# A change to a kernel

A Trainium2 kernel in raw Bass. Each change is traced through the code before it is run; then its result is given, and at the end why.

## The inputs

From the reference program:

~~~python
kernel_name = 'mk_adj_preln_d2_adj_r2_24ec30'
~~~

The reference program's inputs, by name, type and shape:

~~~text
x: float32 [8192, 64]
adj: float32 [8192, 8192]
L0_gnn_t: float32 [1]
L0_gnn_B: float32 [64, 64]
L0_gnn_W1: float32 [65, 128]
L0_gnn_b1: float32 [128]
L0_gnn_W2: float32 [128, 64]
L0_gnn_b2: float32 [64]
L1_gnn_W: float32 [64, 64]
L1_gnn_att_self: float32 [8, 8]
L1_gnn_att_neigh: float32 [8, 8]
L1_gnn_bias: float32 [8, 8]
~~~

## The kernel

This version passes the check below. Parts that the changes do not touch are left out, as marked.

~~~python
from contextlib import ExitStack
# ... lines 2 to 7 stand in the diff
ACT = mybir.ActivationFunctionType
AX = mybir.AxisListType
P = 128
N = 8192
D = 64
HID = 128
HEADS, HD = 8, 8
NB = N // P
W = 512
S = N // W
TB = W // P
CB = 8
# ... lines 20 to 25 stand in the diff
SLOPE = 0.2
MASK = 1e10
LEAD = 505.0
# ... lines 29 to 36 stand in the diff
        def sb(name, shape, dt=F32):
            return ctx.enter_context(nc.sbuf_tensor(name, shape, dt))
        def pb(name, shape, dt=F32):
# ... lines 40 to 57 stand in the diff
        acc_tq = sb("acc_tq", [P, TB, D + 1])
# ... lines 59 to 61 left out
        h1_t = sb("h1_t", [P, W // 2])
        h_strip = sb("h_strip", [P, W // 2])
# ... lines 64 to 67 left out
        ident = sb("ident", [P, P])
        b_t_twice = sb("b_t_twice", [P, D])
        b_t_diag = sb("b_t_diag", [P, 2 * D])
        w1_sb = sb("w1_sb", [P, 2 * HID])
# ... lines 72 to 83 left out
        node = sb("node", [P, NB], I32)
        runmax = sb("runmax", [P, W])
        top_cls = sb("top_cls", [P, TB, 8])
# ... lines 87 to 95 stand in the diff
        agg = sb("agg", [P, TB * D])
        agg_pre = sb("agg_pre", [P, TB * D])
# ... lines 98 to 103 left out
        late_top = sb("late_top", [P, SLOTS])
        late_int = sb("late_int", [P, SLOTS], U32)
        late_s = sb("late_s", [P, SLOTS], U32)
        late_at = sb("late_at", [P, SLOTS])
# ... lines 108 to 114 stand in the diff
        ps_hid = pb("ps_hid", [P, W])
        ps_acc = pb("ps_acc", [P, TB, 2 * D])
        ps_xb = pb("ps_xb", [P, TB, D])
        ps_turn = pb("ps_turn", [P, W])
        ps_feat = pb("ps_feat", [P, TB, FA])
# ... lines 120 to 134 left out
        pro_norm = sem("pro_norm")
        pro_turned = sem("pro_turned")
# ... lines 137 to 145 stand in the diff
        strip_h_done = sem("strip_h_done")
        acc_copied = sem("acc_copied")
        rows_copied = sem("rows_copied")
# ... lines 149 to 156 left out
        h1_t_done = sem("h1_t_done")
        feat_ready = sem("feat_ready")
        feat_done = sem("feat_done")
# ... lines 160 to 169 left out
        cls_row_done = sem("cls_row_done")
        cand_in = sem("cand_in")
        cand_top = sem("cand_top")
        cand_done = sem("cand_done")
        top_kept = sem("top_kept")
        best_done = sem("best_done")
        got = [sem(f"got{w}") for w in range(len(WINDOWS) + 1)]
        late_chain = sem("late_chain")
        late_ready = sem("late_ready")
# ... lines 179 to 184 stand in the diff
        out_done = sem("out_done")
        stored = sem("stored")
        sp_past = sem("sp_past")
        pool_past = sem("pool_past")
        dve_past = sem("dve_past")
        pe_past = sem("pe_past")
        act_past = sem("act_past")
        gen_turned = sem("gen_turned")
        gen_copied = sem("gen_copied")
        gen_neigh_stored = sem("gen_neigh_stored")
        gen_row_in = sem("gen_row_in")
        gen_neigh_in = sem("gen_neigh_in")
        gen_chain = sem("gen_chain")
# ... lines 198 to 206 left out
        x_by_p = x.rearrange("(p b) d -> p b d", b=NB)
        x_by_q = x.rearrange("(s q k) d -> q s (k d)", q=P, k=TB)
# ... lines 209 to 221 stand in the diff
        @block.sync
        def _(sp):
            def load_x(k, b0, b1_):
                sp.dma_start(x_pb[:, b0:b1_, :], x_by_p[:, b0:b1_, :]).then_inc(x_in[k], 16)
            load_x(0, 0, 2 * CB)
            sp.dma_start(slot(0), adj_t[0]).then_inc(chunk_in[0], 16)
            load_x(1, 2 * CB, NB)
            for n in range(1, RING):
# ... lines 230 to 241 stand in the diff
                    load(s, c)
            sp.dma_start(out_by_q[:, S - 1, :], x_pb[:, 0:TB, :].rearrange("q k d -> q (k d)")).then_inc(stored, 16)
            sp.wait_ge(got[len(WINDOWS) - 1], 16 * (LATE - EARLY))
            sp.wait_ge(agg_last_ready, 2)
            sp.dma_start(agg_by_q[:, S - 1, :], agg_last[:, :, :].rearrange("q k d -> q (k d)")).then_inc(agg_last_stored, 16)
            def store(n, t0, t1):
                sp.wait_ge(out_done, n + 1)
                sp.dma_start(out_by_q[:, t0 // TB:t1 // TB, :],
                             gathered[:, t0:t1, :].rearrange("q (s k) d -> q s (k d)", k=TB)).then_inc(stored, 16)
            store(0, 0, EARLY)
            store(1, EARLY, LATE)
            sp.wait_ge(late_out, 16 * SLOTS)
            store(2, LATE, NB)
            sp.wait_ge(stored, 16 * 4)
            sp.wait_ge(flag_done, 1)
# ... lines 257 to 263 stand in the diff
                with sp.Fori(0, S) as s:
                    for k in range(TB):
                        ib = s * TB + k
                        sp.wait_ge(gen_head, s * (TB * HEADS) + (k * HEADS + 1))
# ... lines 268 to 282 left out
        def _(pool):
# ... lines 284 to 329 left out
            def store_agg(s):
                pool.wait_ge(agg_ready, s + 1)
                pool.dma_start(agg_by_q[:, bass.ds(s, 1), :].rearrange("q a f -> q (a f)"), agg[:, :]).then_inc(agg_stored, 16)
            def fetch_candidates(s):
# ... lines 334 to 343 stand in the diff
                        out=gathered[:, t, :], out_offset=None, in_=agg_dram,
                        in_offset=bass.IndirectOffsetOnAxis(ap=best[:, t:t + 1], axis=0),
# ... lines 346 to 366 left out
            for k in range(SLOTS):
                pool.indirect_dma_start(
                    out=late_agg[:, k, :], out_offset=None, in_=agg_dram,
                    in_offset=bass.IndirectOffsetOnAxis(ap=late_from[:, k:k + 1], axis=0),
# ... lines 371 to 387 left out
        def _(act):
# ... lines 389 to 395 left out
            def deviation(g):
                act.wait_ge(pro_var, g + 1)
                act.activation(pstat[:, 3, g * CB:(g + 1) * CB], pstat[:, 2, g * CB:(g + 1) * CB], ACT.Sqrt,
# ... lines 399 to 413 stand in the diff
                act.copy(w_ext[half, k * FA + D:(k + 1) * FA], ps_feat[half, 0, 0:2 * HEADS]).then_inc(w_ext_done, 1)
            def tanh(s):
                act.wait_ge(hid_ready, s + 1)
# ... lines 417 to 425 stand in the diff
                else:
                    act.wait_ge(agg_stored, s * 16)
# ... lines 428 to 463 stand in the diff
            general = act.value_load(flag[0:1, 0:1], min_val=0, max_val=1)
# ... lines 465 to 471 stand in the diff
            def constants():
# ... lines 473 to 501 left out
            def normalise(g):
                b = slice(g * CB, (g + 1) * CB)
                dve.wait_ge(pro_std, g + 1)
                dve.reciprocal(pstat[:, 4, b], pstat[:, 3, b]).then_inc(pro_recip, 1)
# ... lines 506 to 532 stand in the diff
                dve.wait_ge(runmax_turned, s + 1)
                dve.sem_inc(dve_past, 1)
                for k in range(TB):
                    dve.max(top_cls[:, k, :], ps_turn[:, k * P:(k + 1) * P]).then_inc(cls_top, 1)
                dve.wait_ge(cls_top, s * TB + TB)
                dve.sem_inc(dve_past, 1)
# ... lines 539 to 551 stand in the diff
                dve.wait_ge(cand_top, s * TB + TB)
# ... lines 553 to 563 stand in the diff
                dve.wait_ge(acc_tq_done, s + 1)
                dve.tensor_tensor(tmp[:, :, :], ps_xb[:, :, :],
                                  acc_tq[:, :, D:D + 1].to_broadcast([P, TB, D]), ALU.mult).then_inc(chain, 1)
                dve.wait_ge(chain, c0 + 1)
                dve.tensor_tensor(tmp[:, :, :], acc_tq[:, :, 0:D], tmp[:, :, :], ALU.subtract).then_inc(chain, 1)
                dve.wait_ge(chain, c0 + 2)
                dve.wait_ge(x_b2_done, s + 1)
                dve.tensor_tensor(x1, x1, tmp[:, :, :], ALU.add).then_inc(x1_done, 1)
                dve.wait_ge(x1_done, s + 1)
                dve.sem_inc(dve_past, 1)
                dve.tensor_reduce(stat[:, 0, :], x1, AX.X, ALU.add).then_inc(chain, 1)
                dve.wait_ge(chain, c0 + 3)
                dve.tensor_scalar(stat[:, 1, :], stat[:, 0, :], -1.0 / D, None, ALU.mult).then_inc(chain, 1)
                dve.wait_ge(chain, c0 + 4)
                dve.tensor_tensor(cen[:, :, :], x1, wide(stat[:, 1, :], TB), ALU.add).then_inc(chain, 1)
                dve.wait_ge(chain, c0 + 5)
                dve.tensor_tensor(tmp[:, :, :], cen[:, :, :], cen[:, :, :], ALU.mult).then_inc(chain, 1)
                dve.wait_ge(chain, c0 + 6)
                dve.tensor_reduce(stat[:, 2, :], tmp[:, :, :], AX.X, ALU.add).then_inc(var_done, 1)
            def scale_h1(s):
                dve.wait_ge(std_done, s + 1)
                dve.reciprocal(rstd[:, :], stat[:, 3, :]).then_inc(h1_done, 1)
                dve.wait_ge(h1_done, 2 * s + 1)
# ... lines 587 to 607 stand in the diff
                if g < NC:
# ... lines 609 to 621 stand in the diff
            add_bias(S - 2)
            search_classes(S - 1)
            residual(S - 1)
            scale_h1(S - 1)
# ... lines 626 to 658 left out
            for w in range(len(WINDOWS) - 1):
                dve.wait_ge(got[w], 16 * TB * (WINDOWS[w][2] - WINDOWS[w][1]))
            add_x1(0, EARLY)
            search_candidates(S - 1)
# ... lines 663 to 676 stand in the diff
            dve.wait_ge(end_chain, 6)
            dve.scalar_tensor_tensor(good[:, 5:6], good[:, 4:5], float(SLOTS), good[:, 2:3], ALU.is_le, ALU.mult)\
                .then_inc(end_chain, 1)
            dve.wait_ge(end_chain, 7)
# ... lines 681 to 683 left out
            dve.tensor_scalar(flag[:, :], ps_hid[0:1, 0:1], P - 0.5, None, ALU.is_lt).then_inc(flag_done, 1)
            dve.wait_ge(got[len(WINDOWS)], 16 * (NB - LATE))
            add_x1(LATE, NB)
# ... lines 687 to 696 stand in the diff
                dve.sem_inc(gen_head, 1)
                with dve.Fori(0, NB) as ib:
                    dve.wait_ge(gen_row_in, ib * 16 + 16)
                    dve.tensor_scalar(row, row, -1.0, MASK, ALU.add, ALU.mult).then_inc(gen_mask, 1)
                    with dve.Fori(0, HEADS) as h:
# ... lines 702 to 708 stand in the diff
                        dve.scalar_tensor_tensor(sc, sc, SLOPE, sc, ALU.mult, ALU.max).then_inc(gen_chain, 1)
                        dve.wait_ge(gen_chain, c0 + 3)
                        dve.wait_ge(gen_mask, ib * 2 + 1)
                        dve.tensor_tensor(sc, sc, row, ALU.add).then_inc(gen_chain, 1)
                        dve.wait_ge(gen_chain, c0 + 4)
                        dve.tensor_reduce(gap[:, 0, 0:1], sc, AX.X, ALU.max).then_inc(gen_chain, 1)
                        dve.wait_ge(gen_chain, c0 + 5)
# ... lines 716 to 722 stand in the diff
                        dve.wait_ge(gen_chain, c0 + 6)
                        dve.wait_ge(gen_sum, n + 1)
                        dve.tensor_scalar(cen[:, 0:1, :].rearrange("q a d -> q (a d)")[:, bass.ds(h * HD, HD)],
                                          ps_hid[:, 0:HD], gap[:, 3, 1:2], None, ALU.mult).then_inc(gen_chain, 1)
# ... lines 727 to 730 left out
                    dve.scalar_tensor_tensor(tmp[:, 0, :], h1[:, 0, :], 0.0,
                                             x_tq[:, bass.ds(ib, 1), :].rearrange("q a d -> q (a d)"),
                                             ALU.max, ALU.add).then_inc(gen_out, 1)
# ... lines 734 to 744 stand in the diff
            def products(c):
                for b in range(CB):
                    at = (b % 2) * D
                    last = pe.matmul(acc[0][at:at + D, :], x_pb[:, c * CB + b, :], slot(c)[:, b * W:(b + 1) * W],
                                     start=(c == 0 and b < 2), stop=(c == NC - 1 and b >= CB - 2))
                return last
            def sums(c):
                for b in range(CB):
                    at = (b % 4) * QUAD
# ... lines 754 to 761 stand in the diff
                last.then_inc(hid_ready, 1)
            def turn_sums(s):
                pe.wait_ge(rows_copied, s + 1)
                pe.wait_ge(acc_copied, s + 1)
                pe.wait_ge(hid_done, s + 1)
                halves = [(k, slice(half, half + D), slice(k * P + half, k * P + half + D))
# ... lines 768 to 770 left out
                for k in range(TB):
                    for _, to, at in halves[2 * k:2 * k + 2]:
                        pe.matmul(ps_acc[to, k, 0:D], acc_sb[:, at], b_t_twice[:, :], start=True, stop=False)
                    for _, to, at in halves[2 * k:2 * k + 2]:
                        pe.matmul(ps_acc[to, k, 0:D], hidden[:, at], w2_sb[:, :], start=False, stop=True)
                for m in range(2):
                    last = pe.matmul(ps_xb[:, :, :].rearrange("q (h m) d -> q m h d", m=2)[:, m],
                                     h_strip[:, m * P:(m + 1) * P], b_t_diag[:, :], start=True, stop=True)
                last.then_inc(acc_turned, 1)
            def turn_maxima(s):
                pe.wait_ge(runmax_done, s + 1)
                for k in range(TB):
                    last = pe.transpose(ps_turn[:, k * P:(k + 1) * P], runmax[:, k * P:(k + 1) * P], ident[:, :])
                last.then_inc(runmax_turned, 1)
            def turn_h1(s, bank):
                pe.wait_ge(h1_done, 2 * s + 2)
                pe.sem_inc(pe_past, 1)
                for m in range(2):
                    last = pe.transpose(bank[:, m * P:(m + 1) * P],
                                        h1[:, 2 * m:2 * m + 2, :].rearrange("q t d -> q (t d)"), ident[:, :])
                last.then_inc(h1_turned, 1)
            def features(s):
                pe.wait_ge(h1_t_done, s + 1)
                for m in range(2):
                    last = pe.matmul(ps_feat[:, 2 * m:2 * m + 2, :].rearrange("q t f -> q (t f)"),
# ... lines 796 to 839 stand in the diff
            pe.wait_ge(dve_const, 2)
            for k in range(2):
                last = pe.matmul(ps_feat[k * D:(k + 1) * D, 0, 0:2 * HEADS], w_gat_t_sb[:, :], att_diag[:, :],
                                 start=True, stop=True)
            last.then_inc(w_ext_ready, 1)
# ... lines 845 to 850 stand in the diff
            turn_sums(S - 1)
            turn_h1(S - 1, ps_hid)
            features(S - 1)
# ... lines 854 to 857 left out
            with pe.If(general != 0):
                for g in range(NB // 4):
                    if g >= 2:
# ... lines 861 to 875 stand in the diff
                        pe.wait_ge(gen_exp, n + 1)
                        turn(0)
                        for g in range(NB // 4):
                            if g + 1 < NB // 4:
                                turn(g + 1)
                            pe.wait_ge(gen_p_copied, n * (NB // 4) + g + 1)
# ... lines 882 to 889 stand in the diff
# ... lines 890 to 900 left out
        "adj_t": tiles.reshape(S * NC, P, CB * W),
# ... lines 902 to 921 left out
~~~

## The check

Each version is built for the chip and then run in the instruction-level simulator with its race detector on. The run must end, and the outputs must be finite and agree with the reference within bounds. A version can fail by a data race, a semaphore race, a deadlock, NaN or inf, wrong values, a read of memory that it has not written, or a refusal by the build. The simulator fills memory that was never written with NaN and refuses most reads of bytes that still belong to an earlier tile. The race detector takes semaphore waits and drains, with what follows from them, as order. Queue order serves between TensorE's matmuls and transposes, except in the row-tile case below; on another engine it does not order a compute instruction's write after an earlier compute instruction's read, whatever the distance. It also counts as data races, when nothing orders them, two engines on one PSUM bank and 32-partition quadrant, reads included; two matmuls from different row tiles of one tiling mode into one bank and quadrant; and two Pool instructions in which different Q7 cores both read or both write the same 16 partitions, the cores being counted from each operand's start partition. A wait on an engine's compute instruction covers its earlier compute instructions. Most reads of SBUF or PSUM bytes last written under another tensor's name are refused, padding included.

## Change 1, to the kernel above

~~~diff
--- before.py
+++ after.py
@@ -2,6 +2,7 @@
 import concourse.bass as bass
 from concourse import mybir
 F32 = mybir.dt.float32
+F16 = mybir.dt.float16
 I32 = mybir.dt.int32
 U32 = mybir.dt.uint32
 ALU = mybir.AluOpType
@@ -20,6 +21,12 @@
 NC = NB // CB
 RING = 4
 HALF = CB * W // 2
+PAIRED = (0, 1, 2, 5, 6, 7)
+NPAIR = len(PAIRED)
+PBUF = 2
+CLS = 2
+ROUND = 2.0 ** -10
+FLOOR = 2.0 ** -14
 QUAD = 32
 FA = D + 2 * HEADS
 EPS = 1e-5
@@ -29,8 +36,8 @@
 HALF_SCORE = 50.0
 SLOTS = 8
 SPAN = 8192
-WINDOWS = ((11, 0, 3), (12, 3, 7), (13, 7, 11), (14, 11, 14), (15, 14, 15))
-EARLY = 14 * TB
+WINDOWS = ((11, 0, 3), (12, 3, 6), (13, 6, 9), (14, 9, 12), (15, 12, 15))
+EARLY = 12 * TB
 LATE = 15 * TB
 def build(nc, x, adj, adj_t, w1, w1_t, b1, t_in, w2, b2, b_t, w_gat, w_gat_t, att_self, att_neigh, bias, out):
     with ExitStack() as ctx:
@@ -40,18 +47,22 @@
             return ctx.enter_context(nc.psum_tensor(name, shape, dt))
         def sem(name):
             return ctx.enter_context(nc.semaphore(name))
+        raw_dram = nc.dram_tensor("raw_dram", (P, NB * D), F32, kind="Internal").ap()
         agg_dram = nc.dram_tensor("agg_dram", (N, D), F32, kind="Internal").ap()
         neigh_dram = nc.dram_tensor("neigh_dram", (HEADS, N), F32, kind="Internal").ap()
         ring = sb("ring", [P, RING * CB * W])
         gathered = sb("gathered", [P, NB, D])
         ones_cols = sb("ones_cols", [P, QUAD])
-        h_t = sb("h_t", [P, N])
+        h_t = sb("h_t", [P, N // 2])
         x_pb = sb("x_pb", [P, NB, D])
         x_tq = sb("x_tq", [P, NB, D])
-        feats = sb("feats", [P, NB * FA])
-        max_lo = sb("max_lo", [P, HALF])
-        max_hi = sb("max_hi", [P, HALF])
-        cand = sb("cand", [P, TB, NB])
+        scores = sb("scores", [P, NB * 2 * HEADS])
+        feat_stage = sb("feat_stage", [P, TB * D])
+        work = sb("work", [P, 5 * HALF])
+        pairs = [work[:, i * HALF:(i + 1) * HALF] for i in range(PBUF)]
+        half_chunk = [work[:, (2 + i) * HALF:(3 + i) * HALF].bitcast(F16) for i in range(2)]
+        half_max = work[:, 4 * HALF:5 * HALF].bitcast(F16)
+        cand = sb("cand", [P, TB, CLS * NB])
         hidden = sb("hidden", [HID, W])
         acc_sb = sb("acc_sb", [P, W])
         row_sb = sb("row_sb", [P, W])
@@ -87,9 +98,12 @@
         idx_cls = sb("idx_cls", [P, TB, 8], U32)
         top_cand = sb("top_cand", [P, TB, 8])
         idx_cand = sb("idx_cand", [P, TB, 8], U32)
-        cls_row = sb("cls_row", [P, TB], U32)
-        first = sb("first", [P, NB])
-        second = sb("second", [P, NB])
+        cls_row = sb("cls_row", [P, TB, CLS], U32)
+        cls_step = sb("cls_step", [P, TB])
+        at_second = sb("at_second", [P, TB])
+        in_class = sb("in_class", [P, TB])
+        lead = sb("lead", [P, NB, 2])
+        third = sb("third", [P, NB])
         best = sb("best", [P, NB], U32)
         gap = sb("gap", [P, 4, NB])
         good = sb("good", [P, 6])
@@ -108,7 +122,7 @@
         late_k = sb("late_k", [P, SLOTS], U32)
         late_from = sb("late_from", [P, SLOTS], U32)
         late_row = sb("late_row", [P, SLOTS], U32)
-        late_agg = max_hi[:, 0:SLOTS * D].rearrange("q (k d) -> q k d", d=D)
+        late_agg = work[:, 0:SLOTS * D].rearrange("q (k d) -> q k d", d=D)
         flag = sb("flag", [1, 1], I32)
         acc = [pb(f"acc{i}", [P, W]) for i in range(2)]
         row_sums = pb("row_sums", [P, W])
@@ -137,9 +151,16 @@
         pro_h = sem("pro_h")
         chunk_in = [sem(f"chunk_in{r}") for r in range(RING)]
         pe_chunk = sem("pe_chunk")
-        acc_full = sem("acc_full")
-        lo_done = sem("lo_done")
-        hi_done = sem("hi_done")
+        rows_full = sem("rows_full")
+        half_done = sem("half_done")
+        max_done = sem("max_done")
+        pair_done = sem("pair_done")
+        pair_used = sem("pair_used")
+        scores_done = sem("scores_done")
+        raw_stored = sem("raw_stored")
+        cls_step_done = sem("cls_step_done")
+        pick = sem("pick")
+        gen_raw_in = sem("gen_raw_in")
         fold = sem("fold")
         hid_ready = sem("hid_ready")
         hid_done = sem("hid_done")
@@ -179,6 +200,7 @@
         late_in = sem("late_in")
         late_out = sem("late_out")
         end_chain = sem("end_chain")
+        third_chain = sem("third_chain")
         good_done = sem("good_done")
         good_count = sem("good_count")
         flag_done = sem("flag_done")
@@ -209,13 +231,14 @@
         out_by_q = out.rearrange("(s q k) d -> q s (k d)", q=P, k=TB)
         agg_by_q = agg_dram.rearrange("(s q k) d -> q s (k d)", q=P, k=TB)
         classes = adj.rearrange("i (p b) -> (i p) b", b=NB)
-        h_by_block = h_t[0:D, :].rearrange("d (k p m) -> d m k p", k=TB, p=P)
-        h_by_k = h_t[0:D, :].rearrange("d (k n) -> d k n", k=TB)
-        feats_v = feats[:, :].rearrange("q (t f) -> q t f", f=FA)
-        pro_banks = [ps_turn[0:D, :].rearrange("d (k q) -> d k q", q=P),
-                     ps_acc[0:D, :, :]]
+        h_by_pair = h_t[:, :].rearrange("d (m p f) -> d f m p", m=2, p=P)
+        h_by_m = h_t[:, :].rearrange("d (m n) -> d m n", m=2)
+        scores_v = scores[:, :].rearrange("q (t f) -> q t f", f=2 * HEADS)
+        pro_banks = [ps_turn[:, :], ps_acc[:, :, :].rearrange("q k d -> q (k d)")]
         def slot(n):
             return ring[:, (n % RING) * CB * W:(n % RING + 1) * CB * W]
+        def added_by(c):
+            return sum(p <= c for p in PAIRED)
         def wide(a, k, n=D):
             return a.unsqueeze(2).to_broadcast([P, k, n])
         block = ctx.enter_context(nc.Block())
@@ -230,12 +253,19 @@
                 sp.dma_start(slot(n), adj_t[n]).then_inc(chunk_in[n], 16)
             def load(s, c):
                 sp.wait_ge(pe_chunk, s * NC + (c - RING + 1))
-                sp.wait_ge(hi_done, s * NC + (c - RING + 1))
+                sp.wait_ge(half_done, s * NC + (c - RING + 1))
+                sp.sem_inc(sp_past, 1)
+                added = added_by(c - RING) if c >= RING else added_by(c + NC - RING) - NPAIR
+                sp.wait_ge(pair_done, s * NPAIR + added)
                 sp.sem_inc(sp_past, 1)
                 src = adj_t[bass.ds(s * NC + c, 1)].rearrange("a p f -> (a p) f")
                 sp.dma_start(slot(c), src).then_inc(chunk_in[c % RING], 16)
+            def load_first(c):
+                sp.wait_ge(pe_chunk, c - RING + 1)
+                sp.wait_ge(half_done, c - RING + 1)
+                sp.dma_start(slot(c), adj_t[c]).then_inc(chunk_in[c % RING], 16)
             for c in range(RING, NC):
-                load(0, c)
+                load_first(c)
             sp.dma_start(x_tq[:, :, :].rearrange("q (s k) d -> q s (k d)", k=TB), x_by_q).then_inc(x_tq_in, 16)
             with sp.Fori(1, S) as s:
                 for c in range(NC):
@@ -257,7 +287,9 @@
             general = sp.value_load(flag[0:1, 0:1], min_val=0, max_val=1)
             with sp.If(general != 0):
                 sp.wait_ge(gen_copied, NB // 4)
-                sp.dma_start(neigh_dram, h_t[0:HEADS, :]).then_inc(gen_neigh_stored, 16)
+                sp.dma_start(neigh_dram, work[0:HEADS, 0:N]).then_inc(gen_neigh_stored, 16)
+                sp.wait_ge(raw_stored, 16 * S)
+                sp.dma_start(gathered[:, :, :].rearrange("q t d -> q (t d)"), raw_dram).then_inc(gen_raw_in, 16)
                 sp.wait_ge(gen_neigh_stored, 16)
                 adj_rows = adj.rearrange("(s q k) j -> s k q j", q=P, k=TB)
                 out_rows = out.rearrange("(s q k) d -> s k q d", q=P, k=TB)
@@ -334,10 +366,11 @@
                 pool.wait_ge(cls_row_done, s + 1)
                 pool.sem_inc(pool_past, 1)
                 for k in range(TB):
-                    pool.indirect_dma_start(
-                        out=cand[:, k, :], out_offset=None, in_=classes,
-                        in_offset=bass.IndirectOffsetOnAxis(ap=cls_row[:, k:k + 1], axis=0),
-                    ).then_inc(cand_in, 16)
+                    for g in range(CLS):
+                        pool.indirect_dma_start(
+                            out=cand[:, k, g * NB:(g + 1) * NB], out_offset=None, in_=classes,
+                            in_offset=bass.IndirectOffsetOnAxis(ap=cls_row[:, k, g:g + 1], axis=0),
+                        ).then_inc(cand_in, 16)
             def gather(w, t0, t1):
                 for t in range(t0, t1):
                     pool.indirect_dma_start(
@@ -399,15 +432,26 @@
                                bias=eps[:, :], scale=1.0 / D).then_inc(pro_std, 1)
             def place(g):
                 act.wait_ge(pro_turned, g + 1)
-                for half, src in enumerate(pro_banks):
-                    act.copy(h_by_block[:, g * (CB // TB) + half], src).then_inc(pro_h, 1)
+                act.copy(h_by_pair[:, 2 * g:2 * g + 2], pro_banks[g % 2].rearrange("d (f m p) -> d f m p", f=2, m=2))\
+                    .then_inc(pro_h, 1)
+            def halve(s, c, first=False):
+                n = s * (NC - 1)
+                act.wait_ge(chunk_in[c % RING], s * (16 * NC // RING) + 16 * (c // RING + 1))
+                if c >= 2:
+                    act.wait_ge(max_done, n + max(c - 2, 1))
+                elif not first:
+                    act.wait_ge(max_done, n - 1 + c)
+                act.sem_inc(act_past, 1)
+                act.copy(half_chunk[c % 2], slot(c)).then_inc(half_done, 1)
             for g in range(NC + 2):
                 if g < NC:
                     square(g)
                 if g >= 2:
-                    place(g - 2)
+                    halve(0, g - 2, first=True)
                 if g < NC:
                     deviation(g)
+                if g >= 2:
+                    place(g - 2)
             act.wait_ge(w_ext_ready, 1)
             for k in range(2):
                 half = slice(k * D, (k + 1) * D)
@@ -417,9 +461,8 @@
                 act.activation(hidden[:, :], ps_hid[:, :], ACT.Tanh, bias=hid_bias[:, 3:4])\
                     .then_inc(hid_done, 1)
             def strip_h(s):
-                for k in range(2):
-                    act.copy(h_strip[k * D:(k + 1) * D, :].rearrange("d (m q) -> d m q", q=P),
-                             h_by_k[:, 2 * k:2 * k + 2, bass.ds(s * P, P)]).then_inc(strip_h_done, 1)
+                act.copy(h_strip[:, :].rearrange("d (m q) -> d m q", q=P), h_by_m[:, :, bass.ds(s * P, P)])\
+                    .then_inc(strip_h_done, 1)
             def rectify(s, first):
                 if first:
                     act.wait_ge(zero_stored, 16 * (S - WINDOWS[0][0]))
@@ -428,36 +471,69 @@
                 act.sem_inc(act_past, 1)
                 act.wait_ge(agg_pre_ready, s + 1)
                 act.activation(agg[:, :], agg_pre[:, :], ACT.Relu).then_inc(agg_ready, 1)
-            def keep_features(s):
+            def keep_products(s):
+                act.wait_ge(pe_chunk, s * NC + NC)
+                act.copy(acc_sb[:, :], acc[0][:, :]).then_inc(acc_copied, 1)
+            def keep_sums(s, first=False):
+                if first:
+                    act.wait_ge(rows_full, 1)
+                else:
+                    act.wait_ge(pair_used, s * NPAIR + NPAIR)
+                act.copy(row_sb[:, :], row_sums[:, :]).then_inc(rows_copied, 1)
+            def keep_features(s, first=False):
                 act.wait_ge(feat_ready, s + 1)
-                act.copy(feats[:, bass.ds(s * (TB * FA), TB * FA)],
-                         ps_feat[:, :, :].rearrange("q t f -> q (t f)")).then_inc(feat_done, 1)
-            def finish_strip(s, last=False, behind=2):
-                act.wait_ge(acc_full, s + 1)
-                act.copy(acc_sb[:, :], acc[0][:, :]).then_inc(acc_copied, 1)
-                tanh(s)
-                act.wait_ge(pe_chunk, s * NC + NC)
-                act.copy(row_sb[:, :], row_sums[:, :]).then_inc(rows_copied, 1)
-                if behind:
-                    keep_features(s - 1)
-                    rectify(s - 1, behind == 1)
+                if not first:
+                    act.wait_ge(raw_stored, s * 16)
+                act.sem_inc(act_past, 1)
+                act.copy(feat_stage[:, :].rearrange("q (k d) -> q k d", d=D), ps_feat[:, :, 0:D]).then_inc(feat_done, 1)
+                act.copy(scores_v[:, bass.ds(s * TB, TB), :], ps_feat[:, :, D:FA]).then_inc(scores_done, 1)
+                act.wait_ge(feat_done, s + 1)
+                act.dma_start(raw_dram[:, bass.ds(s * (TB * D), TB * D)], feat_stage[:, :]).then_inc(raw_stored, 16)
+            def keep_turned(s):
                 act.wait_ge(acc_turned, s + 1)
                 act.copy(acc_tq[:, :, :], ps_acc[:, :, 0:D + 1]).then_inc(acc_tq_done, 1)
-                if not last:
-                    strip_h(s + 1)
+            def deviation_h1(s):
                 act.wait_ge(var_done, s + 1)
                 act.activation(stat[:, 3, :], stat[:, 2, :], ACT.Sqrt, bias=eps[:, :], scale=1.0 / D)\
                     .then_inc(std_done, 1)
+            def keep_h1(s, bank):
                 act.wait_ge(h1_turned, s + 1)
-                act.activation(h1_t[:, :], (ps_hid if last else ps_turn)[:, 0:W // 2], ACT.Relu).then_inc(h1_t_done, 1)
-            act.wait_ge(pro_h, 2 * NC)
+                act.activation(h1_t[:, :], bank[:, 0:W // 2], ACT.Relu).then_inc(h1_t_done, 1)
+            def strip(s, behind=3):
+                halve(s, 0)
+                keep_products(s - 1)
+                if behind >= 2:
+                    keep_features(s - 2, behind == 2)
+                halve(s, 1)
+                keep_sums(s - 1, behind == 1)
+                tanh(s - 1)
+                halve(s, 2)
+                if behind >= 2:
+                    rectify(s - 2, behind == 2)
+                halve(s, 3)
+                keep_turned(s - 1)
+                strip_h(s)
+                halve(s, 4)
+                deviation_h1(s - 1)
+                halve(s, 5)
+                halve(s, 6)
+                keep_h1(s - 1, ps_turn)
+                halve(s, 7)
+            act.wait_ge(pro_h, NC)
             strip_h(0)
             act.wait_ge(dve_const, 4)
-            finish_strip(0, behind=0)
-            finish_strip(1, behind=1)
-            with act.Fori(2, S - 1) as s:
-                finish_strip(s)
-            finish_strip(S - 1, last=True)
+            strip(1, behind=1)
+            strip(2, behind=2)
+            with act.Fori(3, S) as s:
+                strip(s)
+            keep_products(S - 1)
+            keep_features(S - 2)
+            keep_sums(S - 1)
+            tanh(S - 1)
+            rectify(S - 2, False)
+            keep_turned(S - 1)
+            deviation_h1(S - 1)
+            keep_h1(S - 1, ps_hid)
             act.wait_ge(agg_last_ready, 1)
             keep_features(S - 1)
             act.wait_ge(flag_done, 1)
@@ -465,7 +541,7 @@
             with act.If(general != 0):
                 with act.Fori(0, NB * HEADS) as n:
                     act.wait_ge(gen_max, n + 1)
-                    act.activation(h_t[:, :], h_t[:, :], ACT.Exp, bias=gap[:, 1, 0:1], accum_out=gap[:, 2, 0:1])\
+                    act.activation(work[:, 0:N], work[:, 0:N], ACT.Exp, bias=gap[:, 1, 0:1], accum_out=gap[:, 2, 0:1])\
                         .then_inc(gen_exp, 1)
         @block.vector
         def _(dve):
@@ -506,27 +582,31 @@
                 dve.wait_ge(pro_recip, g + 1)
                 dve.scalar_tensor_tensor(x_pb[:, b, :], x_pb[:, b, :], 0.0, wide(pstat[:, 4, b], CB),
                                          ALU.max, ALU.mult).then_inc(pro_norm, 1)
+            def add_pair(s, c):
+                i = PAIRED.index(c)
+                dve.wait_ge(chunk_in[c % RING], s * (16 * NC // RING) + 16 * (c // RING + 1))
+                dve.wait_ge(pair_used, s * NPAIR + (i - PBUF + 1))
+                dve.sem_inc(dve_past, 1)
+                dve.tensor_tensor(pairs[i % PBUF], slot(c)[:, 0:HALF], slot(c)[:, HALF:2 * HALF], ALU.add)\
+                    .then_inc(pair_done, 1)
             def fold_chunk(s, c):
-                n = s * NC + c
-                dve.wait_ge(chunk_in[c % RING], s * (16 * NC // RING) + 16 * (c // RING + 1))
-                lo, hi = slot(c)[:, 0:HALF], slot(c)[:, HALF:2 * HALF]
-                if c == 0:
-                    dve.tensor_tensor(max_lo[:, :], lo, hi, ALU.max).then_inc(hi_done, 1)
-                elif c == 1:
-                    dve.tensor_tensor(max_hi[:, :], lo, hi, ALU.max).then_inc(hi_done, 1)
+                dve.wait_ge(half_done, s * NC + (c + 1))
+                if c == 1:
+                    dve.tensor_tensor(half_max, half_chunk[0], half_chunk[1], ALU.max).then_inc(max_done, 1)
                 else:
-                    dve.wait_ge(hi_done, n)
-                    dve.tensor_tensor(max_lo[:, :], max_lo[:, :], lo, ALU.max).then_inc(lo_done, 1)
-                    dve.tensor_tensor(max_hi[:, :], max_hi[:, :], hi, ALU.max).then_inc(hi_done, 1)
+                    dve.wait_ge(max_done, s * (NC - 1) + (c - 1))
+                    dve.sem_inc(dve_past, 1)
+                    dve.tensor_tensor(half_max, half_max, half_chunk[c % 2], ALU.max).then_inc(max_done, 1)
             def fold_maxima(s):
-                dve.wait_ge(hi_done, s * NC + NC)
-                dve.wait_ge(lo_done, s * (NC - 2) + NC - 2)
-                dve.tensor_tensor(max_lo[:, :], max_lo[:, :], max_hi[:, :], ALU.max).then_inc(fold, 1)
+                dve.wait_ge(max_done, s * (NC - 1) + (NC - 1))
+                dve.sem_inc(dve_past, 1)
+                dve.tensor_tensor(half_max[:, 0:4 * W], half_max[:, 0:4 * W], half_max[:, 4 * W:8 * W], ALU.max)\
+                    .then_inc(fold, 1)
                 dve.wait_ge(fold, s * 2 + 1)
-                dve.tensor_tensor(max_lo[:, 0:2 * W], max_lo[:, 0:2 * W], max_lo[:, 2 * W:4 * W], ALU.max)\
+                dve.tensor_tensor(half_max[:, 0:2 * W], half_max[:, 0:2 * W], half_max[:, 2 * W:4 * W], ALU.max)\
                     .then_inc(fold, 1)
                 dve.wait_ge(fold, s * 2 + 2)
-                dve.tensor_tensor(runmax[:, :], max_lo[:, 0:W], max_lo[:, W:2 * W], ALU.max)\
+                dve.tensor_tensor(runmax[:, :], half_max[:, 0:W], half_max[:, W:2 * W], ALU.max)\
                     .then_inc(runmax_done, 1)
             def search_classes(s):
                 ts = bass.ds(s * TB, TB)
@@ -539,13 +619,15 @@
                 for k in range(TB):
                     dve.max_index(idx_cls[:, k, :], top_cls[:, k, :], ps_turn[:, k * P:(k + 1) * P])\
                         .then_inc(cls_done, 1)
-                dve.tensor_copy(first[:, ts], top_cls[:, :, 0]).then_inc(top_kept, 1)
+                dve.tensor_copy(third[:, ts], top_cls[:, :, CLS]).then_inc(top_kept, 1)
                 dve.wait_ge(cls_done, s * TB + TB)
-                dve.scalar_tensor_tensor(cls_row[:, :], node[:, ts], float(P), idx_cls[:, :, 0], ALU.mult, ALU.add)\
-                    .then_inc(cls_row_done, 1)
+                dve.scalar_tensor_tensor(cls_row[:, :, :], node[:, ts].unsqueeze(2).to_broadcast([P, TB, CLS]), float(P),
+                                         idx_cls[:, :, 0:CLS], ALU.mult, ALU.add).then_inc(cls_row_done, 1)
+                dve.scalar_tensor_tensor(cls_step[:, :], idx_cls[:, :, 1], -1.0, idx_cls[:, :, 0], ALU.add, ALU.subtract)\
+                    .then_inc(cls_step_done, 1)
             def search_candidates(s):
                 ts = bass.ds(s * TB, TB)
-                dve.wait_ge(cand_in, s * (16 * TB) + 16 * TB)
+                dve.wait_ge(cand_in, s * (16 * TB * CLS) + 16 * TB * CLS)
                 dve.sem_inc(dve_past, 1)
                 for k in range(TB):
                     dve.max(top_cand[:, k, :], cand[:, k, :]).then_inc(cand_top, 1)
@@ -553,11 +635,15 @@
                 dve.sem_inc(dve_past, 1)
                 for k in range(TB):
                     dve.max_index(idx_cand[:, k, :], top_cand[:, k, :], cand[:, k, :]).then_inc(cand_done, 1)
-                dve.tensor_tensor(second[:, ts], top_cls[:, :, 1], top_cand[:, :, 1], ALU.max)\
-                    .then_inc(top_kept, 1)
+                dve.tensor_copy(lead[:, ts, :], top_cand[:, :, 0:2]).then_inc(top_kept, 1)
                 dve.wait_ge(cand_done, s * TB + TB)
-                dve.scalar_tensor_tensor(best[:, ts], idx_cls[:, :, 0], float(NB), idx_cand[:, :, 0],
-                                         ALU.mult, ALU.add).then_inc(best_done, 1)
+                dve.scalar_tensor_tensor(at_second[:, :], idx_cand[:, :, 0], float(NB), cls_step[:, :], ALU.is_ge, ALU.mult)\
+                    .then_inc(pick, 1)
+                dve.scalar_tensor_tensor(in_class[:, :], idx_cls[:, :, 0], float(NB), idx_cand[:, :, 0], ALU.mult, ALU.add)\
+                    .then_inc(pick, 1)
+                dve.wait_ge(pick, s * 2 + 2)
+                dve.scalar_tensor_tensor(best[:, ts], at_second[:, :], float(NB), in_class[:, :], ALU.mult, ALU.add)\
+                    .then_inc(best_done, 1)
             def residual(s):
                 x1 = x_tq[:, bass.ds(s * TB, TB), :]
                 c0 = s * 6
@@ -587,21 +673,30 @@
                 dve.tensor_tensor(h1[:, :, :], cen[:, :, :], wide(rstd[:, :], TB), ALU.mult).then_inc(h1_done, 1)
             def add_bias(s):
                 dve.wait_ge(feat_done, s + 1)
-                dve.tensor_tensor(agg_pre[:, :].rearrange("q (k d) -> q k d", d=D), feats_v[:, bass.ds(s * TB, TB), 0:D],
+                dve.tensor_tensor(agg_pre[:, :].rearrange("q (k d) -> q k d", d=D),
+                                  feat_stage[:, :].rearrange("q (k d) -> q k d", d=D),
                                   bias_row[:, :].unsqueeze(1).to_broadcast([P, TB, D]), ALU.add).then_inc(agg_pre_ready, 1)
             def strip(s, first=False):
+                add_pair(s, 0)
+                add_pair(s, 1)
                 dve.wait_ge(runmax_done, s)
-                for c in range(NC):
-                    fold_chunk(s, c)
-                    if c == 0 and not first:
-                        add_bias(s - 2)
-                    if c == 3:
-                        search_classes(s - 1)
-                        residual(s - 1)
-                    if c == 4:
-                        scale_h1(s - 1)
-                    if c == 6:
-                        search_candidates(s - 1)
+                fold_chunk(s, 1)
+                if not first:
+                    add_bias(s - 2)
+                add_pair(s, 2)
+                fold_chunk(s, 2)
+                fold_chunk(s, 3)
+                search_classes(s - 1)
+                fold_chunk(s, 4)
+                residual(s - 1)
+                add_pair(s, 5)
+                scale_h1(s - 1)
+                fold_chunk(s, 5)
+                add_pair(s, 6)
+                fold_chunk(s, 6)
+                search_candidates(s - 1)
+                add_pair(s, 7)
+                fold_chunk(s, 7)
                 dve.wait_ge(runmax_turned, s)
                 fold_maxima(s)
             for g in range(NC + 1):
@@ -609,13 +704,14 @@
                     centre(g)
                 if g >= 1:
                     normalise(g - 1)
-                if g >= 2:
+                if g >= 3:
                     fold_chunk(0, g - 2)
                 if g < NC:
                     variance(g)
             constants()
             fold_chunk(0, NC - 1)
             fold_maxima(0)
+            dve.sem_inc(pair_done, NPAIR)
             strip(1, first=True)
             with dve.Fori(2, S) as s:
                 strip(s)
@@ -663,14 +759,21 @@
             dve.wait_ge(got[len(WINDOWS) - 1], 16 * (LATE - EARLY))
             add_x1(EARLY, LATE)
             dve.wait_ge(top_kept, 2 * S)
-            dve.tensor_scalar(gap[:, 1, :], first[:, :], -1.0, MASK, ALU.add, ALU.mult).then_inc(end_chain, 1)
-            dve.tensor_scalar(gap[:, 2, :], second[:, :], -1.0, MASK, ALU.add, ALU.mult).then_inc(end_chain, 1)
+            dve.tensor_scalar(gap[:, 0, :], third[:, :], 1.0 + ROUND, None, ALU.mult).then_inc(third_chain, 1)
+            dve.wait_ge(third_chain, 1)
+            dve.scalar_tensor_tensor(gap[:, 0, :], third[:, :], 1.0 - ROUND, gap[:, 0, :], ALU.mult, ALU.max)\
+                .then_inc(third_chain, 1)
+            dve.wait_ge(third_chain, 2)
+            dve.scalar_tensor_tensor(gap[:, 0, :], gap[:, 0, :], FLOOR, lead[:, :, 1], ALU.add, ALU.max).then_inc(third_chain, 1)
+            dve.wait_ge(third_chain, 3)
+            dve.tensor_scalar(gap[:, 1, :], lead[:, :, 0], -1.0, MASK, ALU.add, ALU.mult).then_inc(end_chain, 1)
+            dve.tensor_scalar(gap[:, 2, :], gap[:, 0, :], -1.0, MASK, ALU.add, ALU.mult).then_inc(end_chain, 1)
             dve.wait_ge(end_chain, 2)
             dve.tensor_tensor(gap[:, 3, :], gap[:, 1, :], gap[:, 2, :], ALU.subtract).then_inc(end_chain, 1)
             dve.wait_ge(end_chain, 3)
             dve.tensor_reduce(good[:, 0:1], gap[:, 3, :], AX.X, ALU.min).then_inc(end_chain, 1)
-            dve.wait_ge(feat_done, S)
-            dve.tensor_reduce(good[:, 1:2], feats_v[:, :, D:FA], AX.XY, ALU.max, apply_absolute_value=True)\
+            dve.wait_ge(scores_done, S)
+            dve.tensor_reduce(good[:, 1:2], scores[:, :], AX.X, ALU.max, apply_absolute_value=True)\
                 .then_inc(end_chain, 1)
             dve.wait_ge(end_chain, 5)
             dve.tensor_scalar(good[:, 2:3], good[:, 0:1], LEAD, None, ALU.is_ge).then_inc(end_chain, 1)
@@ -687,10 +790,10 @@
             dve.wait_ge(flag_done, 1)
             general = dve.value_load(flag[0:1, 0:1], min_val=0, max_val=1)
             with dve.If(general != 0):
-                row, neigh, sc = ring[:, 0:N], ring[:, N:2 * N], h_t[:, :]
+                row, neigh, sc = ring[:, 0:N], ring[:, N:2 * N], work[:, 0:N]
                 for g in range(NB // 4):
                     dve.wait_ge(gen_turned, g + 1)
-                    dve.tensor_copy(h_t[0:HEADS, g * W:(g + 1) * W].rearrange("h (q k) -> h k q", k=TB),
+                    dve.tensor_copy(work[0:HEADS, g * W:(g + 1) * W].rearrange("h (q k) -> h k q", k=TB),
                                     acc[g % 2][0:HEADS, :].rearrange("h (k q) -> h k q", k=TB)).then_inc(gen_copied, 1)
                 dve.wait_ge(out_done, 3)
                 dve.wait_ge(stored, 16 * 4)
@@ -702,7 +805,7 @@
                         n = ib * HEADS + h
                         c0 = n * 7
                         dve.wait_ge(gen_neigh_in, n * 16 + 16)
-                        dve.tensor_copy(gap[:, 3, 0:1], feats[:, bass.ds(ib * FA + D + h, 1)]).then_inc(gen_chain, 1)
+                        dve.tensor_copy(gap[:, 3, 0:1], scores[:, bass.ds(ib * (2 * HEADS) + h, 1)]).then_inc(gen_chain, 1)
                         dve.wait_ge(gen_chain, c0 + 1)
                         dve.tensor_scalar(sc, neigh, gap[:, 3, 0:1], None, ALU.add).then_inc(gen_chain, 1)
                         dve.wait_ge(gen_chain, c0 + 2)
@@ -716,7 +819,7 @@
                         dve.tensor_scalar(gap[:, 1, 0:1], gap[:, 0, 0:1], -1.0, None, ALU.mult).then_inc(gen_max, 1)
                         for g in range(NB // 4):
                             dve.wait_ge(gen_p_turned, n * (NB // 4) + g + 1)
-                            dve.tensor_copy(max_lo[:, (g % 2) * W:(g % 2 + 1) * W], acc[g % 2][:, :])\
+                            dve.tensor_copy(work[:, N + (g % 2) * W:N + (g % 2 + 1) * W], acc[g % 2][:, :])\
                                 .then_inc(gen_p_copied, 1)
                         dve.wait_ge(gen_exp, n + 1)
                         dve.reciprocal(gap[:, 3, 1:2], gap[:, 2, 0:1]).then_inc(gen_chain, 1)
@@ -734,11 +837,11 @@
         @block.tensor
         def _(pe):
             def turn_first(g):
-                pe.wait_ge(pro_norm, g + 1)
-                if g:
-                    pe.wait_ge(pro_h, 2 * g)
-                for k in range(CB):
-                    last = pe.transpose(pro_banks[k // 4][:, k % 4, :], x_pb[:, g * CB + k, :], ident[:, :])
+                if g >= 2:
+                    pe.wait_ge(pro_h, g - 1)
+                for j in range(CB // 2):
+                    pair = x_pb[:, g * CB + 2 * j:g * CB + 2 * j + 2, :].rearrange("p b d -> p (b d)")
+                    last = pe.transpose(pro_banks[g % 2][:, j * P:(j + 1) * P], pair, ident[:, :])
                 last.then_inc(pro_turned, 1)
             def arrived(s, c):
                 pe.wait_ge(chunk_in[c % RING], s * (16 * NC // RING) + 16 * (c // RING + 1))
@@ -754,8 +857,17 @@
                     last = pe.matmul(row_sums[at:at + QUAD, :], ones_cols[:, :], slot(c)[:, b * W:(b + 1) * W],
                                      start=(c == 0 and b < 4), stop=(c == NC - 1 and b >= CB - 4))
                 return last
+            def paired_sums(s, c):
+                i = PAIRED.index(c)
+                pe.wait_ge(pair_done, s * NPAIR + (i + 1))
+                pe.sem_inc(pe_past, 1)
+                for b in range(CB // 2):
+                    last = pe.matmul(row_sums[b * QUAD:(b + 1) * QUAD, :], ones_cols[:, :],
+                                     pairs[i % PBUF][:, b * W:(b + 1) * W], start=(c == 0), stop=(c == NC - 1))
+                last.then_inc(pair_used, 1)
+                return last
             def mlp_hidden(s):
-                pe.wait_ge(strip_h_done, 2 * s + 2)
+                pe.wait_ge(strip_h_done, s + 1)
                 for k in range(2):
                     last = pe.matmul(ps_hid[:, k * (W // 2):(k + 1) * (W // 2)], w1_sb[:, k * HID:(k + 1) * HID],
                                      h_strip[:, :], start=True, stop=True)
@@ -796,44 +908,44 @@
                                      h1_t[:, m * P:(m + 1) * P], w_ext[:, :], start=True, stop=True)
                 last.then_inc(feat_ready, 1)
             def strip(s):
-                pe.wait_ge(rows_copied, s)
+                pe.wait_ge(acc_copied, s)
                 for c in (0, 1):
                     arrived(s, c)
-                    sums(c)
+                    products(c).then_inc(pe_chunk, 1)
+                pe.wait_ge(rows_copied, s)
+                pe.sem_inc(pe_past, 1)
+                paired_sums(s, 0)
+                paired_sums(s, 1)
                 turn_maxima(s - 1)
                 turn_sums(s - 1)
-                for c in (0, 1):
-                    products(c).then_inc(pe_chunk, 1)
-                for c in (2, 3):
-                    arrived(s, c)
-                    products(c)
-                for c in (2, 3):
-                    sums(c).then_inc(pe_chunk, 1)
+                arrived(s, 2)
+                products(2).then_inc(pe_chunk, 1)
+                arrived(s, 3)
+                products(3)
+                paired_sums(s, 2)
+                sums(3).then_inc(pe_chunk, 1)
+                arrived(s, 4)
+                sums(4)
+                turn_h1(s - 1, ps_turn)
                 for c in (4, 5):
                     arrived(s, c)
-                    sums(c)
-                turn_h1(s - 1, ps_turn)
-                for c in (4, 5):
                     products(c).then_inc(pe_chunk, 1)
+                paired_sums(s, 5)
                 for c in (6, 7):
                     arrived(s, c)
-                    last = products(c)
-                last.then_inc(acc_full, 1)
+                    products(c).then_inc(pe_chunk, 1)
+                features(s - 1)
+                paired_sums(s, 6)
+                paired_sums(s, 7)
                 mlp_hidden(s)
-                for c in (6, 7):
-                    sums(c).then_inc(pe_chunk, 1)
-                features(s - 1)
             pe.wait_ge(pool_const, 3)
             for c in range(NC):
                 arrived(0, c)
-                if c < NC - 1:
-                    sums(c)
+                last = sums(c)
+                if c == NC - 1:
+                    last.then_inc(rows_full, 1)
                 pe.wait_ge(pro_norm, c + 1)
-                last = products(c)
-                if c == NC - 1:
-                    last.then_inc(acc_full, 1)
-                    last = sums(c)
-                last.then_inc(pe_chunk, 1)
+                products(c).then_inc(pe_chunk, 1)
                 if c == 0:
                     pe.wait_ge(pool_const, 12)
                 turn_first(c)
@@ -845,6 +957,7 @@
             pe.wait_ge(dve_const, 6)
             pe.wait_ge(w_ext_done, 2)
             mlp_hidden(0)
+            pe.sem_inc(pair_used, NPAIR)
             with pe.Fori(1, S) as s:
                 strip(s)
             turn_maxima(S - 1)
@@ -861,15 +974,17 @@
                         pe.wait_ge(gen_copied, g - 1)
                     for k in range(4):
                         last = pe.transpose(acc[g % 2][0:HEADS, k * P:(k + 1) * P],
-                                            feats_v[:, g * 4 + k, D + HEADS:FA], ident[:, :])
+                                            scores_v[:, g * 4 + k, HEADS:2 * HEADS], ident[:, :])
                     last.then_inc(gen_turned, 1)
+                pe.wait_ge(gen_raw_in, 16)
+                raw = gathered[:, :, :].rearrange("q t d -> q (t d)")
                 with pe.Fori(0, NB) as ib:
                     with pe.Fori(0, HEADS) as h:
                         n = ib * HEADS + h
                         def turn(g):
                             if g >= 2:
                                 pe.wait_ge(gen_p_copied, n * (NB // 4) + g - 1)
-                            neighbours = h_t[:, g * W:(g + 1) * W].rearrange("p (q k) -> p k q", k=TB)
+                            neighbours = work[:, g * W:(g + 1) * W].rearrange("p (q k) -> p k q", k=TB)
                             for k in range(4):
                                 last = pe.transpose(acc[g % 2][:, k * P:(k + 1) * P], neighbours[:, k], ident[:, :])
                             last.then_inc(gen_p_turned, 1)
@@ -882,8 +997,8 @@
                             for k in range(4):
                                 j = g * 4 + k
                                 at = (g % 2) * W + k * P
-                                last = pe.matmul(ps_hid[:, 0:HD], max_lo[:, at:at + P],
-                                                 feats[:, bass.ds(h * HD + j * FA, HD)],
+                                last = pe.matmul(ps_hid[:, 0:HD], work[:, N + at:N + at + P],
+                                                 raw[:, bass.ds(h * HD + j * D, HD)],
                                                  start=(j == 0), stop=(j == NB - 1))
                         last.then_inc(gen_sum, 1)
 def kernel(x, adj, L0_gnn_t, L0_gnn_B, L0_gnn_W1, L0_gnn_b1, L0_gnn_W2, L0_gnn_b2,
~~~

### Trace

1. Hunks in the diff's order.
- Constants and windows: `PAIRED`, `CLS`, `ROUND`; WINDOWS and EARLY move.
- Buffers: `h_t` halves to [128, 4096]; `feats` becomes `scores`, `feat_stage` and `raw_dram`; `max_lo` and `max_hi` become `work` (pairs, fp16 chunks, fp16 maximum); `cand`, `cls_row`, `lead` and `third` change.
- `late_agg` moves into `work`; semaphores are renamed or added.
- Views: `h_by_pair`, `h_by_m`, `scores_v`, full-height `pro_banks`.
- SP: `load` waits on `half_done` and `pair_done`; the general path reloads raw features.
- Pool: two candidate fetches per tile.
- ACT: `place`, `halve`, a single-copy `strip_h`, the split `strip`.
- DVE: `add_pair`, fp16 folds, two-class search, new gap code.
- PE: paired transposes in `turn_first`, `paired_sums`, reordered `strip`; the general path uses `work`, `scores` and `raw`.

2. Space. Per partition, `h_t` gives back 16 KiB, `feats` 20 KiB and the two maxima 16 KiB. `work` takes 40 KiB, `scores` 4, `feat_stage` 1 and `cand` 1 more. The total shrinks, so space closes. `work` has 5 * 2048 = 10240 words, and the highest general index is 8192 + 1024 = 9216.

3. Do the fp16 buffers have ordered reuse? `halve(0,2)` waits `max_done >= 1`, the fold that read `half_chunk[0]` and `[1]`. c=3 also waits 1 and c=4 waits 2, the fold of chunk 2. In strip s, c=0 waits 7s-1 (fold 6 of the previous strip) and c=1 waits 7s (fold 7). `half_max` is rewritten at c=1 only after `dve.wait_ge(runmax_done, s)`. Closed.

4. Do the pair buffers and ring slots have ordered reuse? For strip 1, `add_pair(1,0)` waits `pair_used >= 5`, met by `pe.sem_inc(pair_used, NPAIR)`. For s=2, i=0 waits 11, which covers i=4 of strip 1, the last user of `pairs[0]`; i=1 waits 12. `load(s,4)` waits `pe_chunk` 8s+1, `half_done` 8s+1 and `pair_done` 6s+1, which are all readers of chunk 0. For chunk 3 the increment sits on `sums(3)`, after `products(3)`. `load(s,0)` waits `pair_done` 6s-3, which covers chunk 4's predecessors; chunk 4 itself is unpaired and read by PE and ACT. Closed.

5. Can strip s stall? PE needs `runmax_done`, then `hid_done`, which ACT gives in `tanh(s-1)` after `halve(s,1)`. ACT's `halve(s,3)` needs the fold of chunk 1, which DVE does early. DVE's `residual` waits `acc_tq_done`, set after `halve(s,3)`; its preceding `fold_chunk(s,4)` needs `halve(s,4)`, which follows `keep_turned` and so needs PE's `turn_sums`. `turn_h1` needs `scale_h1`, whose predecessor `add_pair(s,5)` needs `pair_used` 6s+2, already posted by the pairs of chunks 0 and 1. `features` needs `keep_h1`, after `halve(s,6)`; chunk 6 needs `pe_chunk` 8s+3. No cycle appears.

6. Prologue banks. `turn_first(g)` alternates `ps_turn` and `ps_acc` and waits `pro_h >= g-1`, that is `place(g-2)`, the last reader of that bank. The PE loop still has `pe.wait_ge(pro_norm, c + 1)` before it. Closed for order; contents are next.

7. What does `h_t` hold now? `turn_first` transposes `x_pb[:, g*CB+2j : +2, :]` viewed as `p (b d)`. The output partition is therefore half*64 + d, with half the parity of the block. As `x_by_p` is `(p b) d` with b=64, the node is p*64 + 8g + 2j + half. `place` splits j with `(f m p)`, so j = 2f + m. The node is 4*(16p + 2g + f) + 2m + half. `h_by_pair` stores it at column m*2048 + 16p + (2g+f). So (m, half) holds residue 2m + half modulo 4.

8. What did it hold before? The old `place` put block 4*bank + k at k*2048 + 16p + 2g + bank in `h_t`, residue k. The old `strip_h` copied `h_by_k[:, 2 * k:2 * k + 2, ...]` into partition half k, so (half, m) held residue 2*half + m. For half=1, m=0 the old residue is 2 and the new one is 1; for half=0, m=1 the old is 1 and the new is 2. Blocks 1 and 2 have changed places.

9. Does any consumer follow the new order? The question is settled by the readers of `h_strip`.
- `turn_sums` is unchanged: it writes `ps_xb[:, :, :].rearrange("q (h m) d -> q m h d", m=2)[:, m]` from `h_strip[:, m * P:(m + 1) * P]` and `b_t_diag`. The matmul output's (h, d) columns come from the diagonal blocks, so h is the partition half and the tile is t = 2h + m, the old residue order.
- `mlp_hidden` still writes half k to `ps_hid[:, k * (W // 2):...]` with columns (m, q), so column block 2k + m. `tanh` copies it straight, and `turn_sums` pairs `hidden[:, at]` with `acc_sb[:, at]`, block k for block k.
- `strip_h` now copies `h_by_m[:, :, bass.ds(s * P, P)]` with no permutation.
Nothing undoes the exchange.

10. Could the other side have moved as well? `residual` combines `ps_xb` tile k with `acc_tq` tile k, then adds to `x1 = x_tq[:, bass.ds(s * TB, TB), :]`, loaded by `x_by_q` = `(s q k) d`, so tile k is residue k. `adj_t`'s arrangement is in omitted lines, but the diff does not touch it. For node 1 of strip 0 (q=0, k=1), `ps_xb[0,1]` comes from h=0, m=1, which now is node 2's normalised features. Node 1 therefore subtracts its row sum times node 2's projection, and takes node 2's hidden value in `hidden`. Shapes and waits all agree, so nothing refuses it. The builds of `b_t_diag` and `w1_sb` are left out and unchanged; both served the old order.

11. Is the error visible? `tmp = acc_tq - ps_xb * rowsum` enters `x1` directly; `x1` is added to the gathered aggregate in `add_x1` and also feeds `h1`. Half of all nodes are affected, in every strip. The general path adds the same `x_tq`, so taking it does not repair the values. The values stay finite.

12. Remaining places, briefly. `best`: `cls_step` = idx1-1-idx0, and when `idx_cand >= 64` the result is 64*idx1 + idx_cand - 64, correct. `cand_in` counts 16*4*2 per strip, matching eight fetches. `feat_stage` is rewritten after `raw_stored` and after `rectify` of the preceding strip waited `agg_pre_ready`. `late_agg` over `pairs[0]` follows the last pair matmul through `turn_maxima(S-1)`, whose semaphore covers the earlier PE reads. The fp16 margin can only send a run to the general path. No earlier stop appears.

13. Weighing: ordering, progress and space close. The residue exchange of steps 7 to 10 is certain on every schedule. The forecast is a run that ends with finite outputs that miss the reference.

Verdict before the run: it gives wrong values (chance of passing: 5 in 100).

### Result

The version failed with a semaphore race.

~~~text
SemaphoreRace: The program ends on core 0 but no engine of the core is ordered after these semaphore increments. Wait for each on core 0 before the program ends (a plain Pool drain also waits for Pool's own DMAs):
  semaphore $130 raw_stored: Activation (I-1287) (incremented it to 256)
~~~

## Trying a fix

The message says that the end of the program is not ordered after the increment that takes `raw_stored` to 256. `keep_features` issues one store to `raw_dram` per strip, each adding 16, so 16 strips give 256. ACT waits only `s * 16` before the next copy, at most 240. The one wait for `16 * S` is the change's line inside `sp.If(general != 0)`, skipped when the flag is 0. The repair must put that wait on both paths. Before `sp.wait_ge(flag_done, 1)`, SP already collects its final stores, and the reload still follows. A second fault stands in steps 7 to 10, which hold: partition half h and column block m carry residue 2m + h, while `mlp_hidden` and the `ps_xb` view assume 2h + m. Both outputs must go to tile 2m + h.

~~~diff
--- before.py
+++ after.py
@@ -284,4 +284,5 @@
             store(2, LATE, NB)
             sp.wait_ge(stored, 16 * 4)
+            sp.wait_ge(raw_stored, 16 * S)
             sp.wait_ge(flag_done, 1)
             general = sp.value_load(flag[0:1, 0:1], min_val=0, max_val=1)
@@ -289,5 +290,4 @@
                 sp.wait_ge(gen_copied, NB // 4)
                 sp.dma_start(neigh_dram, work[0:HEADS, 0:N]).then_inc(gen_neigh_stored, 16)
-                sp.wait_ge(raw_stored, 16 * S)
                 sp.dma_start(gathered[:, :, :].rearrange("q t d -> q (t d)"), raw_dram).then_inc(gen_raw_in, 16)
                 sp.wait_ge(gen_neigh_stored, 16)
@@ -870,5 +870,6 @@
                 pe.wait_ge(strip_h_done, s + 1)
                 for k in range(2):
-                    last = pe.matmul(ps_hid[:, k * (W // 2):(k + 1) * (W // 2)], w1_sb[:, k * HID:(k + 1) * HID],
+                    last = pe.matmul(ps_hid[:, :].rearrange("q (m k p) -> q k m p", m=2, p=P)[:, k],
+                                     w1_sb[:, k * HID:(k + 1) * HID],
                                      h_strip[:, :], start=True, stop=True)
                 last.then_inc(hid_ready, 1)
@@ -887,5 +888,5 @@
                         pe.matmul(ps_acc[to, k, 0:D], hidden[:, at], w2_sb[:, :], start=False, stop=True)
                 for m in range(2):
-                    last = pe.matmul(ps_xb[:, :, :].rearrange("q (h m) d -> q m h d", m=2)[:, m],
+                    last = pe.matmul(ps_xb[:, :, :].rearrange("q (m h) d -> q m h d", m=2)[:, m],
                                      h_strip[:, m * P:(m + 1) * P], b_t_diag[:, :], start=True, stop=True)
                 last.then_inc(acc_turned, 1)
~~~

SP reaches 256 on either path, and the last store depends on nothing that SP does later, so no cycle arises. The hidden block for half k now lands at 2m + k, and the projection at 2m + h, matching the residues that `place` stores. The new risks are the strided `ps_hid` output, whose form follows the old strided `ps_xb` output, and a value fault in the fp16 search or in left-out builders. Space and counts stay unchanged, so a pass is likely. Chance of passing: 83 in 100.

The patched version passed the check.

The run confirms that the patched version ends cleanly with right values; it was not run on a chip. The moved wait cures the open end and gives up no part of the change. No run tested the two layout hunks alone. "Both outputs must go to tile 2m + h" is too strong: a producer that keeps the old residue order would also serve. The failed run skipped the general branch, and nothing printed shows that the patched run took it, so the pass does not bear that branch out. Likely still to mend: DVE's general-branch writes to `work`, with no printed DVE wait on `late_out` before them.

## Why change 1 failed

The rule comes from the message: some engine must be ordered after every DMA's increment before the program ends, on whichever path runs. Before the change the features stayed in SBUF, so there was no such store. On a chip the skipped path reads nothing from `raw_dram`, so no output depends on the last store, and harm there is unclear. For the layout, a producer and its readers must agree on one residue order.

The trace in hindsight. Step 13's "ordering, progress and space close" was wrong as to ordering. Step 12 used `raw_stored` only to clear reuse of `feat_stage`; no step asked who waits for its last increment. Its "No earlier stop appears" was therefore false. Step 1 had noted that the general path reloads raw features, and the wait for the full count stands beside that reload, under `sp.If(general != 0)`. It was assumed that a store with a matching wait somewhere was covered on every path.

Step 12 also cleared `late_agg` only against the earlier pair matmuls. Its words now open `work`, which the general branch overwrites first, where it used to write `h_t`. No step asked whether the late transfers are done by then. The lines that use `late_agg` last are left out, so that hazard is likely rather than shown, and the patched version leaves it as it was.

Steps 7 to 10 stand when recounted: the new residue is 2m + half against the old 2 * half + m. The patched version alters both consumers to match, but no run had the wait without those two hunks, so the wrong values were not seen in a run. The forecast failed through an omission, not through the layout arithmetic.

To carry over. When a change adds a DMA's semaphore increments, find what orders some engine after the last of them and check that this holds on every path to the program's end, not only inside a runtime `If`.
